# A change to a kernel

A Trainium2 kernel in raw Bass. Each change is traced through the code before it is run; then its result is given, and at the end why.

## The inputs

The reference program's inputs, by name, type and shape:

~~~text
x: float32 [3125, 128]
src: int32 [53125]
dst: int32 [53125]
edge_attr_32: float32 [53125, 32]
L0_gnn_Wq: float32 [128, 128]
L0_gnn_bq: float32 [128]
L0_gnn_Wk: float32 [128, 128]
L0_gnn_bk: float32 [128]
L0_gnn_Wv: float32 [128, 128]
L0_gnn_bv: float32 [128]
L0_gnn_We: float32 [32, 8]
L0_gnn_be: float32 [8]
L0_gnn_Wo: float32 [128, 128]
L0_gnn_bo: float32 [128]
L1_gnn_W: float32 [128, 128]
L1_gnn_b: float32 [128]
~~~

## The kernel

This version passes the check below. Parts that the changes do not touch are left out, as marked.

~~~python
from contextlib import ExitStack
import numpy as np
import concourse.bass as bass
from concourse import mybir
F32 = mybir.dt.float32
BF16 = mybir.dt.bfloat16
F16 = mybir.dt.float16
I32 = mybir.dt.int32
ALU = mybir.AluOpType
ACT = mybir.ActivationFunctionType
AX_X = mybir.AxisListType.X
P = 128
# ... lines 13 to 16 left out
T = 13
GE = P * T
GROUPS = -(-E // GE)
H = 8
DH = 16
D = 128
EF = 32
C = H * (DH + 1)
HT = H * T
# ... lines 26 to 29 left out
HI, LO = 50, 64
PCH = 5
CH = [(0, 4), (4, 8), (8, 12), (12, 13)]
NCH = len(CH)
# ... lines 34 to 36 left out
        self.nc, self.eng, self.sem, self.base, self.k = nc, eng, sem, base, 0
# ... lines 38 to 47 left out
def wait_apart(eng, sem, value, passed):
    if not isinstance(value, int):
        value = eng.to_reg(value)
    eng.wait_ge(*passed)
    eng.wait_ge(sem, value)
NA = 11
# ... lines 54 to 81 left out
def build(nc, x, src_t, dst_t, dst_before, dst_after, dst_first, dst_run, src_run, attr, wqkv, bqkv, we, be, wo, bo, w1t, b1,
# ... lines 83 to 93 left out
    with ExitStack() as ctx:
        def sb(name, shape, dt=F32):
            return ctx.enter_context(nc.sbuf_tensor(name, shape, dt))
        def pb(name, shape, dt=F32):
            return ctx.enter_context(nc.psum_tensor(name, shape, dt))
        def sem(name):
            return ctx.enter_context(nc.semaphore(name))
        ident = sb("ident", [P, P])
        iota = sb("iota", [P, P])
        imj = sb("imj", [P, P])
# ... lines 104 to 128 left out
        fwd_reset8 = sb("fwd_reset8", [P, GROUPS, H, T])
        bwd_reset8 = sb("bwd_reset8", [P, GROUPS, H, T])
        fwd_mask = sb("fwd_mask", [P, GROUPS, T])
        bwd_mask = sb("bwd_mask", [P, GROUPS, T])
        part_reset = sb("part_reset", [P, 2, GROUPS])
        part_rows = sb("part_rows", [2 * GROUPS, P], BF16)
# ... lines 135 to 140 stand in the diff
        oh_hi = sb("oh_hi", [P, 2, HI, T], BF16)
        rep_hi = sb("rep_hi", [P, LO, T], BF16)
        nloc = sb("nloc", [P, GROUPS, T])
        oh_lo = sb("oh_lo", [P, 2, LO, T], BF16)
        xt = sb("xt", [P, NT, D + 1])
        xn = sb("xn", [P, 4, D])
# ... lines 147 to 155 left out
        qwin = sb("qwin", [P, 2, D])
        xwin = sb("xwin", [P, 2, D + 1])
        kv = sb("kv", [P, 2, T, 2 * D])
        S = sb("S", [P, 2, T, P])
        ST = sb("ST", [P, 2, T, P])
# ... lines 161 to 213 left out
        oh_keys = [ST[:].rearrange("p a t e -> p (a t e)").bitcast(BF16),
# ... lines 215 to 220 left out
        b1d = ST[:].rearrange("p a t e -> p (a t e)")[:, 0:NT * D].rearrange("p (n d) -> p n d", d=D)
# ... lines 222 to 230 left out
        same_dst, same_src, far_dst, dst_rep, src_rep = [ST[:, 0, i, :] for i in range(5)]
        sc_rep = S[:, 0, 0:H, :]
        sc_seen = S[:, 1, 0:H, :]
        e_wv = wv[:, 0, :]
        e_attr = attr_s[0:EF, 0, 3, :]
        e_idx = sb("e_idx", [P, 2], I32)
        e_ids = sb("e_ids", [P, 2])
# ... lines 238 to 250 stand in the diff
        p_c2 = ps_b[:, 416:416 + H]
        p_rc = ps_c[:, 0:C + 1]
        p_fb = ps_c[:, 256:256 + H]
        s_in = sem("s_in")
        s_w = sem("s_w")
# ... lines 256 to 263 left out
        s_base = sem("s_base")
# ... lines 265 to 268 left out
        s_dlocb = [sem(f"s_dlocb{i}") for i in range(2)]
# ... lines 270 to 280 left out
        s_oh = sem("s_oh")
        s_hist = sem("s_hist")
        s_od = sem("s_od")
        s_idx = sem("s_idx")
        s_attr = [sem(f"s_attr{i}") for i in range(2)]
        s_qwin = [sem(f"s_qwin{i}") for i in range(2)]
        s_xwin = [sem(f"s_xwin{i}") for i in range(2)]
        s_kv = [[sem(f"s_kv{i}_{c}") for c in range(NCH)] for i in range(2)]
        s_S = sem("s_S")
        s_Sa = sem("s_Sa")
# ... lines 291 to 296 stand in the diff
        s_bias = sem("s_bias")
        s_sc = sem("s_sc")
        s_v1 = sem("s_v1")
        s_v1T = sem("s_v1T")
        s_cf = sem("s_cf")
# ... lines 302 to 331 left out
        s_dA = sem("s_dA")
# ... lines 333 to 359 left out
        (s_e_blank, s_e_init, s_e_idx, s_e_attr, s_e_rep, s_e_repT, s_e_bias, s_e_sc, s_e_scT, s_e_z, s_e_exp, s_e_wv,
         s_e_sum, s_e_new, s_e_own) = (s_stp, s_st, s_qt, s_prod, s_bias, s_sc, s_v1, s_v1T, s_cf, s_cfT, s_v2, s_v2T,
# ... lines 362 to 374 left out
        sum_banks = [ps_r, ps_q[0]]
        count_banks = [ps_q[0], ps_q[1], ps_s[0], ps_s[1], ps_b, ps_c, ps_f]
        turned = [ps_f, ps_c]
        def h1_of(i):
            bank = [ps_q[0], ps_q[1], ps_s[0], ps_s[1], ps_b, ps_r, turned[1]][i // 4]
            return bank[:, i % 4 * D:(i % 4 + 1) * D]
        def known(g):
            return isinstance(g, int)
# ... lines 383 to 386 left out
        def _(sp):
            for c in range(NT // PCH):
                rows = slice(PCH * c, PCH * c + PCH)
                sp.dma_start(xt[:, rows, 0:D], node_rows(x)[:, rows, :]).then_inc(s_xin[c], 16)
            for dst, src in ((wqkv_s[:], wqkv), (bqkv_s[:], bqkv.partition_broadcast(P)), (ident[:], ident_in)):
                sp.dma_start(dst, src).then_inc(s_w, 16)
            for dst, src in ((iota[:], iota_in), (imj[:], imj_in),
# ... lines 394 to 405 left out
            for c in range(NT // PCH):
                sp.wait_ge(s_qkv, PCH * (c + 1))
                rows = slice(PCH * c, PCH * c + PCH)
                sp.dma_start(node_rows(q_tab)[:, rows, :], qkv[:, c % 2, :, 0:D]).then_inc(s_tab[c % 2], 16)
                sp.dma_start(node_rows(kv_tab)[:, rows, :], qkv[:, c % 2, :, D:3 * D]).then_inc(s_tab[c % 2], 16)
# ... lines 411 to 416 left out
            sp.wait_ge(s_base, 1)
            sp.wait_ge(s_tab[0], 32 * 3)
            sp.wait_ge(s_tab[1], 32 * 2)
            sp.wait_ge(s_dloc_st, 16)
            def base_of(g):
                return sp.value_load(base_i[0:1, g:g + 1] if known(g) else base_i[0:1, bass.ds(g, 1)],
# ... lines 423 to 429 stand in the diff
                if not (known(g) and g < 2):
                    wait_apart(sp, s_bias, g - 1, (s_base, 1))
                sp.dma_start(attr_s[:, b, 0:3, :],
# ... lines 433 to 439 stand in the diff
                sp.dma_start(qwin[:, b, :], q_tab[bass.ds(w, P), :]).then_inc(s_qwin[b], 16)
            def load_nodes(g, b):
                w = base_of(g)
                if not (known(g) and g < 2):
                    wait_apart(sp, s_x2, 2 * g - 2, (s_base, 1))
                sp.dma_start(xwin[:, b, 0:D], x[bass.ds(w, P), :]).then_inc(s_xwin[b], 16)
            def store_nodes(g, b):
                w = base_of(g)
                wait_apart(sp, s_x2, 2 * g + 2, (s_base, 1))
                if not (known(g) and g == 0):
                    wait_apart(sp, s_x2st, 16 * g, (s_base, 1))
# ... lines 451 to 467 stand in the diff
                sp.wait_ge(s_od_st, 16)
                sp.dma_start(od_t[:], od_tab.rearrange("(p n) o -> p (n o)", n=NT)).then_inc(s_odl, 16)
                store_nodes(GROUPS - 1, 1)
                sp.wait_ge(s_x2st, 16 * GROUPS)
                sp.wait_ge(s_pad, 16)
            with sp.Else():
# ... lines 474 to 477 left out
                with sp.Fori(0, TILES) as k:
                    wait_apart(sp, s_e_idx, 2 * k + 2, (s_base, 1))
# ... lines 480 to 483 left out
                with sp.Fori(0, NT) as n:
                    sp.dma_start(e_old, state_tab[bass.ds(n * P, P), :]).then_inc(s_n_got, 16)
                    sp.dma_start(e_kv[:, 0:D], x[bass.ds(n * P, P), :]).then_inc(s_n_got, 16)
                    wait_apart(sp, s_n_x2, 2 * n + 2, (s_base, 1))
                    sp.dma_start(x2_tab[bass.ds(n * P, P), :], x2[:, 0, :]).then_inc(s_n_put, 16)
                    wait_apart(sp, s_n_put, 16 * n + 16, (s_base, 1))
                sp.dma_start(od_t[:], od_tab.rearrange("(p n) o -> p (n o)", n=NT)).then_inc(s_odl, 16)
            for c in range(NT // PCH):
                rows = slice(PCH * c, PCH * c + PCH)
                sp.dma_start(xt[:, rows, :], node_rows(x2_tab)[:, rows, :]).then_inc(s_x2l[c], 16)
            sp.wait_ge(s_dinv, 1)
            sp.dma_start(dinv_tab.rearrange("(p n) o -> p (n o)", n=NT), dinv_t[:]).then_inc(s_dvst, 16)
            for c in range(NT // PCH):
                rows = slice(PCH * c, PCH * c + PCH)
                sp.wait_ge(s_hs, PCH * (c + 1))
                sp.dma_start(node_rows(hs_tab)[:, rows, :], hs_t[:, rows, :]).then_inc(s_hsst, 16)
            sp.wait_ge(s_dvst, 16)
            def load_window(g, b):
                w = base_of(g)
                if not (known(g) and g < 2):
                    wait_apart(sp, s_y1, g - 1, (s_base, 1))
                sp.dma_start(xwin[:, b, 0:D], x2_tab[bass.ds(w, P), 0:D]).then_inc(s_xw1[b], 16)
                sp.dma_start(xwin[:, b, D:D + 1], dinv_tab[bass.ds(w, P), :]).then_inc(s_xw1[b], 16)
            def store_out(g, b):
                w = base_of(g)
                wait_apart(sp, s_y1, g + 1, (s_base, 1))
                if not (known(g) and g == 0):
                    wait_apart(sp, s_yst, 16 * g, (s_base, 1))
                sp.dma_start(out[bass.ds(w, P), :], y_out[:, b, :]).then_inc(s_yst, 16)
            with sp.If_eq(in_order, 1):
                load_window(0, 0)
                load_window(1, 1)
                with sp.Fori(1, GROUPS // 2) as n:
# ... lines 517 to 522 left out
            with sp.Else():
# ... lines 524 to 527 left out
                def node_tile(n, rows=P):
# ... lines 529 to 531 left out
                    wait_apart(sp, s_n_y1, n + 1, (s_base, 1))
                    sp.dma_start(out[bass.ds(n * P, rows), :], y_out[0:rows, 0, :]).then_inc(s_n_put1, 16)
                    wait_apart(sp, s_n_put1, 16 * n + 16, (s_base, 1))
                with sp.Fori(0, NT - 1) as n:
# ... lines 536 to 538 left out
        def _(pool):
# ... lines 540 to 544 left out
            def gather(g, b):
# ... lines 546 to 548 left out
                for c, (t0, t1) in enumerate(CH):
                    for t in range(t0, t1):
# ... lines 551 to 554 left out
            with pool.If_eq(in_order, 1):
                gather(0, 0)
                gather(1, 1)
                with pool.Fori(1, GROUPS // 2) as n:
                    gather(2 * n, 0)
                    gather(2 * n + 1, 1)
            with pool.Else():
                pool.wait_ge(s_e_init, 16 * (NT + 1))
                with pool.Fori(0, TILES) as k:
                    wait_apart(pool, s_e_idx, 2 * k + 2, (s_tab[0], 32 * 3))
                    for i, (rows, tab, j) in enumerate(((e_query, q_tab, 0), (e_kv, kv_tab, 1), (e_old, state_tab, 0),
                                                        (e_od[:, 0:1], od_tab, 1))):
                        pool.indirect_dma_start(out=rows, out_offset=None, in_=tab, in_offset=at(j)).then_inc(s_e_got[i], 16)
# ... lines 568 to 580 left out
            with pool.If_eq(in_order, 1):
                gather1(0, 0)
                gather1(1, 1)
                with pool.Fori(1, DG // 2) as m:
                    gather1(2 * m, 0)
                    gather1(2 * m + 1, 1)
            with pool.Else():
                pool.wait_ge(s_e_init1, 16 * NT)
                with pool.Fori(0, TILES) as k:
# ... lines 590 to 597 left out
        def _(dve):
# ... lines 599 to 634 left out
            def qkv_tile(i):
# ... lines 636 to 639 left out
                V.tensor_tensor(qkv[:, c % 2, i % PCH, :], ps_q[i % 2][:, 0:3 * D], bqkv_s[:],
# ... lines 641 to 649 left out
            def structure(i):
# ... lines 651 to 656 left out
                if i == 4:
                    V.tensor_copy(base_i[:], base_f[:]).then_inc(s_base, 1)
# ... lines 659 to 698 left out
            pre.mark(V.tensor_tensor(part_reset[:, 0, :], dst_i[:, :, T - 1], before_i[:], ALU.not_equal))
            pre.mark(V.tensor_tensor(part_reset[:, 1, :], dst_i[:, :, 0], after_i[:], ALU.not_equal))
            pre.mark(V.tensor_tensor(fwd_reset[:, :, 1:], dst_i[:, :, 1:], dst_i[:, :, :-1], ALU.not_equal))
            pre.mark(V.memset(fwd_reset[:, :, 0:1], 1.0))
            pre.mark(V.tensor_tensor(bwd_reset[:, :, :-1], dst_i[:, :, 1:], dst_i[:, :, :-1], ALU.not_equal))
            pre.mark(V.memset(bwd_reset[:, :, T - 1:T], 1.0))
# ... lines 705 to 710 stand in the diff
            pre.mark(V.tensor_scalar(fwd_mask[:], fwd_mask[:], BIG, None, ALU.mult))
            pre.then(V.tensor_scalar(bwd_mask[:], bwd_mask[:], BIG, None, ALU.mult))
            def col(tile, g):
                return tile[:, g:g + 1] if known(g) else tile[:, bass.ds(g, 1)]
            def col3(tile, g):
                return (tile[:, g:g + 1, :] if known(g) else tile[:, bass.ds(g, 1), :]).rearrange("p g t -> p (g t)")
            def shift_matrix(g, b, used, ready):
                if not (known(g) and g < 2):
                    dve.wait_ge(used, g - 1)
                V.tensor_scalar(shift[:, b, :], imj[:], col(delta, g), None, ALU.is_equal).then_inc(ready, 1)
# ... lines 721 to 732 stand in the diff
            V.tensor_copy(part_rows[0:GROUPS, :], ps_b[0:GROUPS, 0:P]).then_inc(s_partrow, 1)
            V.tensor_copy(part_rows[GROUPS:, :], ps_b[GROUPS:2 * GROUPS, 0:P][:, ::-1]).then_inc(s_partrow, 1)
            pre.mark(V.tensor_copy(iota_b[:], iota[:]))
            pre.mark(V.tensor_copy(rep_hi[:], iota[:, 0:LO].unsqueeze(2).to_broadcast([P, LO, T])))
            pre.then(V.tensor_scalar(part_i, src_i[:], 6, None, ALU.logical_shift_right))
            pre.then(V.tensor_copy(hi_f[:], part_i))
            pre.then(V.tensor_scalar(part_i, src_i[:], LO - 1, None, ALU.bitwise_and))
            pre.then(V.tensor_copy(lo_f[:], part_i))
            pre.mark(V.memset(od_s[:], 0.0))
            dve.wait_ge(s_reset8, 2 * H)
            dve.wait_ge(s_line, 16)
            def source_one_hots(g, b, parts=(0, 1)):
                if 0 in parts and not (known(g) and g < 2):
                    dve.wait_ge(s_hist, g - 1)
                for i in parts:
                    oh, part, m = ((oh_hi, hi_f, HI), (oh_lo, lo_f, LO))[i]
                    V.tensor_tensor(oh[:, b], col3(part, g).unsqueeze(1).to_broadcast([P, m, T]),
                                    rep_hi[:, 0:m, :], ALU.is_equal).then_inc(s_oh, 1)
            def add_counts(g):
# ... lines 752 to 758 stand in the diff
                return (tile[:, g:g + 1] if known(g) else tile[:, bass.ds(g, 1)]).rearrange("p g h t -> p (g h t)")
            def lines(g):
                return (line[:, g:g + 1, :] if known(g) else line[:, bass.ds(g, 1), :]).rearrange("p g t -> p (g t)")
            def mask8(tile, g):
                return col3(tile, g).unsqueeze(1).to_broadcast([P, H, T])
            def scores(g, b, st, more):
                def product(c):
                    t0, t1 = CH[c]
                    w = t1 - t0
                    dve.wait_ge(s_kv[b][c], 16 * w * ((g - b) // 2 + 1) if known(g) else (g + (2 - b)) * (8 * w))
                    dve.wait_ge(s_qt, NCH * g + c + 1)
# ... lines 770 to 776 stand in the diff
                    st.mark(V.tensor_reduce(sc[:, :, t0:t1].rearrange("p h t -> p t h"),
                                            prod[:, c % 2, 0:t1 - t0, :].rearrange("p t (h d) -> p t h d", d=DH),
                                            AX_X, ALU.add))
                product(0)
                for c in range(NCH):
                    if c + 1 < NCH:
# ... lines 783 to 786 left out
                V.tensor_tensor(sc[:], sc[:], p_bias.rearrange("p (t h) -> p h t", h=H), ALU.add).then_inc(s_sc, 1)
                if more:
                    source_one_hots(g + 1, 1 - b, (0,))
                dve.wait_ge(s_sc, g + 1)
                V.tensor_tensor_scan(out=flat(f1), data0=reset8(fwd_reset8, g), data1=flat(sc), initial=BIG,
                                     op0=ALU.add, op1=ALU.max).then_inc(s_v1, 1)
                if more:
# ... lines 794 to 807 left out
            def first_row(g, st):
                if not (known(g) and g == 0):
                    dve.wait_ge(s_rc, g)
                st.mark(V.tensor_scalar(isf[:], iota[0:H, :], col(ofirst[0:H], g), None, ALU.is_equal))
# ... lines 812 to 832 left out
            def combine(g, b, st, edges, more, next_st):
# ... lines 834 to 836 left out
                if more:
                    shift_matrix(g + 2, b, s_rc, s_S)
                st.sync()
                st.mark(V.tensor_tensor(R[:, b, 0:C].rearrange("p (h e) -> p h e", h=H),
                                        p_rc[:, 0:C].rearrange("p (h e) -> p h e", h=H),
# ... lines 842 to 848 stand in the diff
                    scan_partitions(g + 1, 1 - b, next_st)
                dve.wait_ge(s_R, g + 1)
                r3 = R[:, b, 0:C].rearrange("p (h e) -> p h e", h=H)
                st.mark(V.tensor_scalar(rden[:].unsqueeze(2), r3[:, :, DH:DH + 1], 1e-10, None, ALU.add))
                if edges:
# ... lines 854 to 858 left out
            def new_rows(g, b):
# ... lines 860 to 863 left out
                V.tensor_tensor(x2[:, b, 0:D], ps_f[:, D:2 * D], xwin[:, b, 0:D], ALU.add).then_inc(s_x2, 1)
# ... lines 865 to 869 left out
            def step(g, b, edges=True, nodes=True, more=True, far=True):
                A = Steps(nc, dve, s_dA, NA * g)
                B = Steps(nc, dve, s_dB, NB * (g - 1))
                if edges:
                    scores(g, b, A, more)
                if nodes:
                    combine(g - 1, 1 - b, B, edges, edges and more, A)
                    B.check(NB)
                else:
                    scan_partitions(g, b, A)
# ... lines 880 to 887 stand in the diff
                    scan_partitions_back(g, b, A)
                    shifted(g, b, A)
# ... lines 890 to 896 stand in the diff
            source_one_hots(0, 0)
            def tile_ids(k, st, idx_ready, rep_ready):
                V.tensor_copy(e_idx[:, 0:1], dst_i[:].rearrange("p g t -> p (g t)")[:, bass.ds(k, 1)]).then_inc(idx_ready, 1)
                V.tensor_copy(e_idx[:, 1:2], src_i[:].rearrange("p g t -> p (g t)")[:, bass.ds(k, 1)]).then_inc(idx_ready, 1)
                dve.wait_ge(idx_ready, 2 * k + 2)
# ... lines 902 to 904 left out
            def edge_tile(k):
# ... lines 906 to 908 left out
                st.mark(V.tensor_scalar(same_dst, ps_s[0][:, 0:P], e_ids[:, 0:1], None, ALU.is_equal))
                st.then(V.tensor_scalar(same_src, ps_s[0][:, P:2 * P], e_ids[:, 1:2], None, ALU.is_equal))
# ... lines 911 to 919 left out
                for i in range(2):
                    st.then(V.tensor_tensor(sc_seen[:, 4 * i:4 * i + 4, :], ps_q[i][:].rearrange("p (h e) -> p h e", e=P),
# ... lines 922 to 935 left out
                st.mark(V.tensor_tensor(e_new[:, H:H + C], e_new[:, H:H + C], ps_r[:, 0:C], ALU.add))
                st.mark(V.tensor_tensor(e_new[:, H + C:SC], e_old[:, H + C:SC], ps_r[:, C:C + 1], ALU.add))
                st.sync()
                V.tensor_tensor(e_od[:, 1:2], e_od[:, 0:1], ps_r[:, C + 1:C + 2], ALU.add).then_inc(s_e_new, 1)
# ... lines 940 to 942 left out
            def node_tile(n):
# ... lines 944 to 951 left out
                V.tensor_tensor(x2[:, 0, 0:D], ps_f[:, D:2 * D], e_kv[:, 0:D], ALU.add).then_inc(s_n_x2, 1)
                V.tensor_copy(x2[:, 0, D:D + 1], e_old[:, H + C:SC]).then_inc(s_n_x2, 1)
                st.check(NN)
            def edge_tile1(k):
# ... lines 956 to 958 left out
                V.tensor_scalar(same_dst, ps_s[0][:, 0:P], e_ids[:, 0:1], None, ALU.is_equal).then_inc(s_e_same1, 1)
# ... lines 960 to 962 left out
                V.tensor_tensor(e_new[:, 0:D], e_old[:, 0:D], ps_r[:, 0:D], ALU.add).then_inc(s_e_new1, 1)
                dve.wait_ge(s_e_put1, 16 * k + 16)
            def node_tile1(n):
# ... lines 966 to 972 left out
                V.tensor_tensor(nrm[:], ss[:], y_, ALU.mult).then_inc(s_n_norm1, 1)
                dve.wait_ge(s_n_th1, n + 1)
                st.then(V.tensor_scalar(a_, y_, 1e15, th[:], ALU.min, ALU.mult))
                V.scalar_tensor_tensor(out=y_out[:, 0, :], in0=agn[:], scalar=a_, in1=xwin[:, 0, 0:D],
                                       op0=ALU.mult, op1=ALU.add).then_inc(s_n_y1, 1)
# ... lines 978 to 984 stand in the diff
                    step(2 * n, 0)
                    step(2 * n + 1, 1)
                step(GROUPS - 2, 0, far=False)
                step(GROUPS - 1, 1, more=False, far=False)
                step(GROUPS, 0, edges=False)
            with dve.Else():
                dve.wait_ge(s_Sa, NCH - 1)
# ... lines 992 to 996 left out
                with dve.Fori(0, TILES) as k:
                    edge_tile(k)
                with dve.Fori(0, NT) as n:
# ... lines 1000 to 1058 left out
            def shift1(g, b):
                if not (known(g) and g < 2):
                    dve.wait_ge(s_agg1, g - 1)
                V.tensor_scalar(shift[:, b, :], imj[:], col(delta, g), None, ALU.is_equal).then_inc(s_shift1, 1)
            def run_one_hots(n, t):
                if t == 0 and not (known(n) and n == 0):
                    dve.wait_ge(s_cnt, 2 * n)
                V.tensor_scalar(oh_key(t), iota_key, run_col(src_key, n, t), None, ALU.is_equal).then_inc(s_ohr, 1)
                V.tensor_scalar(oh_node[:, t, :], iota_b[:], run_col(src_hi, n, t), None, ALU.is_equal).then_inc(s_ohr, 1)
# ... lines 1068 to 1070 left out
            def out_rows(g, b, more=True, run=None):
# ... lines 1072 to 1082 left out
                if more:
# ... lines 1084 to 1102 left out
            def pair(n, j, more=True, far=True):
                out_rows(2 * n, 0, more=more)
                if far:
                    dve.wait_ge(s_g1[j], 8 * T * (n + 2 - j))
                    set_idx(2 * n + 5, j, s_idx1)
                out_rows(2 * n + 1, 1, more=more, run=n + 2 if far else None)
            with dve.If_eq(in_order, 1):
# ... lines 1110 to 1117 left out
                with dve.Fori(1, DG // 2 - 1) as m:
                    pair(2 * m, 0)
                    pair(2 * m + 1, 1)
                pair(DG - 2, 0, far=False)
                pair(DG - 1, 1, more=False, far=False)
            with dve.Else():
                V.memset(e_new, 0.0).then_inc(s_e_blank1, 1)
                dve.wait_ge(s_e_init1, 16 * NT)
                with dve.Fori(0, TILES) as k:
                    edge_tile1(k)
                with dve.Fori(0, NT) as n:
                    node_tile1(n)
        @block.scalar
        def _(act):
            A = nc.scalar
            for i in range(NT):
# ... lines 1134 to 1136 left out
                A.activation(hT[:, i % 2, :], ps_s[i % 2][:, 0:D], ACT.Relu).then_inc(s_hT, 1)
            act.wait_ge(s_dlocT, TILES // DQ)
            A.copy(dloc_rows[:].rearrange("q c p -> q (c p)"), ps_f[0:DQ, :]).then_inc(s_dlocrow, 1)
            act.wait_ge(s_in, 16 * 18)
            for t in range(T):
                A.copy(be_r[:, t, :], be_s[:]).then_inc(s_ber, 1)
            def one_hots(g, b, chunks):
                if 0 in chunks and not (known(g) and g < 2):
                    act.wait_ge(s_agg, g - 1)
                for c in chunks:
                    t0, t1 = CH[c]
                    for t in range(t0, t1):
                        A.activation(S[:, b, t, :], iota[:], ACT.Abs, bias=nloc[:, g, t:t + 1] if known(g) else
# ... lines 1150 to 1155 stand in the diff
                    act.wait_ge(s_o, g)
                A.copy(agT[:], ps_f[:, 0:D]).then_inc(s_agT, 1)
            def carry_factor(g):
                act.wait_ge(s_dfac, g + 1)
                A.activation(fac[:], dfac[:], ACT.Exp).then_inc(s_fac, 1)
            def weights(g):
                act.wait_ge(s_z, g + 1)
                if not (known(g) and g == 0):
# ... lines 1164 to 1179 stand in the diff
                A.copy(fwd_reset8[:, :, h, :], fwd_reset[:]).then_inc(s_reset8, 1)
# ... lines 1181 to 1191 stand in the diff
                    wait_apart(act, s_e_z, 2 * k + 2, (s_reset, 2))
                    A.activation(e_exp[:], e_exp[:], ACT.Exp).then_inc(s_e_exp, 1)
                with act.Fori(0, NT) as n:
                    wait_apart(act, s_n_agTp, n + 1, (s_reset, 2))
                    A.copy(agT[:], ps_f[:, 0:D]).then_inc(s_n_agT, 1)
            for i in range(NT):
# ... lines 1198 to 1200 left out
                A.activation(hT[:, i % 2, :], turned[i % 2][:, 0:D], ACT.Relu).then_inc(s_h2T, 1)
                if i == 0:
                    act.wait_ge(s_dinv, 1)
                A.activation(b1d[:, i, :], b1_s[:], ACT.Copy, scale=dinv_t[:, i:i + 1]).then_inc(s_b1d, 1)
            act.wait_ge(s_nc, 1)
            A.activation(lnv[:], rat[:], ACT.Ln, bias=1.0).then_inc(s_ln, 1)
            def norm_part(g):
                act.wait_ge(s_norm1, g + 1)
                A.activation(th[:], nrm[:], ACT.Tanh).then_inc(s_th1, 1)
            def one_hots1(n, j):
# ... lines 1211 to 1213 left out
                for t0, t1 in CH:
                    for t in range(t0, t1):
                        A.activation(S[:, j, t, :], iota[:], ACT.Abs, bias=nloc[:, g, t:t + 1] if known(g) else
                                     nloc[:, bass.ds(g, 1), t:t + 1].rearrange("p g t -> p (g t)")).then_inc(s_Sab, 1)
                    act.wait_ge(s_Sab, TA * GROUPS + T * n + t1)
                    A.activation(S[:, j, t0:t1, :], S[:, j, t0:t1, :], ACT.Relu, bias=1.0, scale=-1.0).then_inc(s_S1, 1)
            def count_copies(n, k):
# ... lines 1221 to 1224 left out
                for (h0, h1), bank in zip(BANKS[i0:i1], count_banks[i0:i1]):
                    A.copy(counts[:, h0:h1, :], bank[:, 0:(h1 - h0) * P].rearrange("p (h e) -> p h e", e=P))\
                        .then_inc(s_cntc, 1)
            with act.If_eq(in_order, 1):
# ... lines 1229 to 1232 left out
                def pair(n, j, more=True, far=True):
                    if more:
                        count_copies(n + 1, 0)
                    norm_part(2 * n)
                    if more:
                        count_copies(n + 1, 1)
                    if far:
                        one_hots1(n + 2, j)
                    norm_part(2 * n + 1)
                with act.Fori(0, DG // 2 - 1) as m:
                    pair(2 * m, 0)
                    pair(2 * m + 1, 1)
                pair(DG - 2, 0, far=False)
                pair(DG - 1, 1, more=False, far=False)
            with act.Else():
                with act.Fori(0, NT) as n:
                    wait_apart(act, s_n_z1, n + 1, (s_reset, 2))
                    A.activation(hsq[:, 0, :], agn[:], ACT.Square, accum_out=ss[:]).then_inc(s_n_ss1, 1)
                    wait_apart(act, s_n_norm1, n + 1, (s_reset, 2))
                    A.activation(th[:], nrm[:], ACT.Tanh).then_inc(s_n_th1, 1)
        @block.tensor
        def _(pe):
            M = nc.tensor
            pe.wait_ge(s_w, 16 * 3)
            def turn_tile(i):
# ... lines 1258 to 1260 left out
                M.transpose(ps_s[i % 2][:, 0:D], xn[:, i % 4, :], ident[:]).then_inc(s_xnT, 1)
            turn_tile(0)
            for i in range(NT):
# ... lines 1264 to 1268 left out
                M.matmul(ps_q[i % 2][:, 0:3 * D], hT[:, i % 2, :], wqkv_s[:], start=True, stop=True).then_inc(s_qkvp, 1)
                if i == 15:
                    pe.wait_ge(s_in, 16 * 18)
                    pe.wait_ge(s_faults, 1)
                    M.transpose(ps_b[0:1, 0:P], faults[:], ident[:]).then_inc(s_faultsT, 1)
                if i == NT - 1:
                    pe.wait_ge(s_dloc, 1)
                    for c in range(TILES // DQ):
                        M.transpose(ps_f[0:DQ, c * P:(c + 1) * P],
                                    dloc[:].rearrange("p g t -> p (g t)")[:, c * DQ:(c + 1) * DQ], ident[:]).then_inc(s_dlocT, 1)
            pe.wait_ge(s_part, 1)
            M.transpose(ps_b[0:2 * GROUPS, 0:P], part_reset[:].rearrange("p k g -> p (k g)"), ident[:]).then_inc(s_partT, 1)
            def bias(g, b, parts):
                if 0 in parts:
                    if not (known(g) and g == 0):
                        pe.wait_ge(s_sc, g)
                    M.matmul(p_bias, ones_row[:], be_r[:].rearrange("p t h -> p (t h)"), start=True, stop=False)
                    pe.wait_ge(s_attr[b], 32 * ((g - b) // 2 + 1) if known(g) else (g + (2 - b)) * 16)
                for k in parts:
                    r, w = (P, 4 * H) if k < 3 else (EF, H)
                    mm = M.matmul(p_bias[:, 4 * H * k:4 * H * k + w], attr_s[0:r, b, k, :], we4[0:r, 0:w],
                                  start=False, stop=k == 3)
                if 3 in parts:
                    mm.then_inc(s_bias, 1)
            def query(g, b, chunks):
                if 0 in chunks:
# ... lines 1295 to 1309 stand in the diff
                for t in range(T):
                    mm = M.matmul(ps_r[:, 0:C + 1], S[:, b, t, :], wv[:, t, :], start=(t == 0), stop=(t == T - 1))
# ... lines 1312 to 1344 stand in the diff
                    M.transpose(p_c2, c2[:, 1:P + 1], ident[0:H, 0:H]).then_inc(s_cbT, 1)
                if nodes:
                    pe.wait_ge(s_agT, g)
                    if not (known(g) and g == 1):
                        pe.wait_ge(s_x2, 2 * g - 2)
# ... lines 1350 to 1365 stand in the diff
                    step(2 * n, 0)
                    step(2 * n + 1, 1)
                step(GROUPS - 2, 0)
                step(GROUPS - 1, 1, more=False)
                step(GROUPS, 0, edges=False)
            with pe.Else():
                past = (s_part, 1)
                with pe.Fori(0, TILES) as k:
                    wait_apart(pe, s_e_rep, 2 * k + 2, past)
                    M.transpose(ps_s[0][:, 0:P], dst_rep, ident[:])
                    M.transpose(ps_s[0][:, P:2 * P], src_rep, ident[:]).then_inc(s_e_repT, 1)
                    wait_apart(pe, s_e_attr, 16 * k + 16, past)
                    M.matmul(ps_b[:, 0:H], ones_row[:], be_s[:], start=True, stop=False)
                    M.matmul(ps_b[:, 0:H], e_attr, we4[0:EF, 0:H], start=False, stop=True).then_inc(s_e_bias, 1)
                    wait_apart(pe, s_e_sc, k + 1, past)
                    for h in range(H):
                        mm = M.transpose(ps_q[h // 4][:, h % 4 * P:(h % 4 + 1) * P], sc_rep[:, h, :], ident[:])
                    mm.then_inc(s_e_scT, 1)
                    wait_apart(pe, s_e_wv, 2 * k + 2, past)
                    M.matmul(ps_r[:, 0:C + 1], same_dst, e_wv, start=True, stop=True)
                    M.matmul(ps_r[:, C + 1:C + 2], same_src, e_wv[:, C:C + 1], start=True, stop=True).then_inc(s_e_sum, 1)
                with pe.Fori(0, NT) as n:
                    wait_apart(pe, s_n_agn, n + 1, past)
                    M.transpose(ps_f[:, 0:D], agn[:], ident[:]).then_inc(s_n_agTp, 1)
                    wait_apart(pe, s_n_agT, n + 1, past)
                    M.matmul(ps_f[:, D:2 * D], ones_row[:], bo_s[:], start=True, stop=False)
                    M.matmul(ps_f[:, D:2 * D], agT[:], wo_s[:], start=False, stop=True).then_inc(s_n_o, 1)
            def turn_node(i):
# ... lines 1394 to 1396 left out
                M.transpose(turned[i % 2][:, 0:D], xn[:, i % 4, :], ident[:]).then_inc(s_xn2T, 1)
            turn_node(0)
            for i in range(NT):
# ... lines 1400 to 1402 left out
                M.matmul(h1_of(i), hT[:, i % 2, :], w1_s[:], start=True, stop=True).then_inc(s_h1, 1)
            def count(n):
# ... lines 1405 to 1408 left out
                for (h0, h1), bank in zip(BANKS, count_banks):
                    M.matmul(bank[:, 0:(h1 - h0) * P], zeros_b[:, 0:P], zeros_b[:, 0:(h1 - h0) * P], start=True, stop=False)
                for k, (i0, i1) in enumerate(HALVES):
                    for t in range(T):
                        if k == 0 and t % 4 == 0:
                            pe.wait_ge(s_ohr, 2 * T * n + 2 * min(t + 4, T))
                        for (h0, h1), bank in zip(BANKS[i0:i1], count_banks[i0:i1]):
                            mm = M.matmul(bank[:, 0:(h1 - h0) * P].rearrange("p (h e) -> p h e", e=P)
                                          [:, :, ROW0[t]:ROW0[t] + W],
                                          oh_node[:, t, :], oh_key(t)[:, h0 * W:h1 * W], start=False, stop=t == T - 1)
                    mm.then_inc(s_cnt, 1)
            def carried(g, b):
                pe.wait_ge(s_shift1, g + 1)
                pe.wait_ge(s_R1, g + 1)
                M.matmul(sum_banks[b][:, 0:D], shift[:, b, :], R[:, 1 - b, 0:D], start=False, stop=True).then_inc(s_agg1, 1)
            def counted_sums(n):
                for i in range(NT):
                    if i in (0, BANKS[HALVES[1][0]][0]):
                        pe.wait_ge(s_cntc, len(BANKS) * n + HALVES[0 if i == 0 else 1][1])
                    M.matmul(ps_r[:, 0:D], counts[:, i, :], hs_t[:, i, :], start=(i == 0), stop=False)
                carried(2 * n, 0)
            def gathered_sums(n, j, more=True):
                pe.wait_ge(s_cntc, len(BANKS) * (n + 1) + (1 if more else 0))
                pe.wait_ge(s_S1, NCH * (n + 1))
                pe.wait_ge(s_g1[j], 8 * T * (n + 2 - j))
                for t in range(T):
                    M.matmul(sum_banks[1][:, 0:D], S[:, j, t, :], kv[:, j, t, 0:D], start=(t == 0), stop=False)
                carried(2 * n + 1, 1)
            def pair(n, j, more=True):
                counted_sums(n)
                if more:
                    count(n + 1)
                gathered_sums(n, j, more)
            with pe.If_eq(in_order, 1):
# ... lines 1443 to 1446 left out
                with pe.Fori(1, DG // 2 - 1) as m:
# ... lines 1448 to 1450 left out
                pair(DG - 1, 1, more=False)
            with pe.Else():
                with pe.Fori(0, TILES) as k:
                    wait_apart(pe, s_e_rep1, 2 * k + 2, past)
                    M.transpose(ps_s[0][:, 0:P], dst_rep, ident[:]).then_inc(s_e_repT1, 1)
                    wait_apart(pe, s_e_same1, k + 1, past)
                    wait_apart(pe, s_e_got1[0], 16 * k + 16, past)
                    M.matmul(ps_r[:, 0:D], same_dst, e_kv[:, 0:D], start=True, stop=True).then_inc(s_e_sum1, 1)
def kernel(**inputs):
# ... lines 1460 to 1462 left out
    def filled(v, rows, value=0):
        full = np.full((rows,) + v.shape[1:], value, v.dtype)
# ... lines 1465 to 1473 left out
    before = np.concatenate([np.full(1, -1, np.int32), runs[:-1, T - 1]]).reshape(GROUPS, P).T
    after = np.concatenate([runs[1:, 0], np.full(1, -1, np.int32)]).reshape(GROUPS, P).T
    attr = filled(a["edge_attr_32"], GROUPS * GE).reshape(GROUPS, P, T * EF).transpose(0, 2, 1)
    rows, cols = np.indices((P, P)).astype(np.float32)
    ins = {
# ... lines 1479 to 1491 left out
        "ident_in": np.eye(P, dtype=np.float32), "iota_in": cols, "imj_in": rows - cols,
# ... lines 1493 to 1501 left out
~~~

## The check

Each version is built for the chip and then run in the instruction-level simulator with its race detector on. The run must end, and the outputs must be finite and agree with the reference within bounds. A version can fail by a data race, a semaphore race, a deadlock, NaN or inf, wrong values, a read of memory that it has not written, or a refusal by the build. The simulator fills memory that was never written with NaN and refuses most reads of bytes that still belong to an earlier tile. The race detector takes semaphore waits and drains, with what follows from them, as order. Queue order serves between TensorE's matmuls and transposes, except in the row-tile case below; on another engine it does not order a compute instruction's write after an earlier compute instruction's read, whatever the distance. It also counts as data races, when nothing orders them, two engines on one PSUM bank and 32-partition quadrant, reads included; two matmuls from different row tiles of one tiling mode into one bank and quadrant; and two Pool instructions in which different Q7 cores both read or both write the same 16 partitions, the cores being counted from each operand's start partition. A wait on an engine's compute instruction covers its earlier compute instructions. Most reads of SBUF or PSUM bytes last written under another tensor's name are refused, padding included.

## Change 1, to the kernel above

~~~diff
--- before.py
+++ after.py
@@ -135,6 +135,7 @@
         line = sb("line", [H, 2 * GROUPS, P], BF16)
         dloc_rows = sb("dloc_rows", [DQ, TILES // DQ, P], BF16)
         dloc_b = sb("dloc_b", [P, 2, GE], BF16)
+        nrow = sb("nrow", [P, 1])
         lo_f = sb("lo_f", [P, GROUPS, T], BF16)
         hi_f = sb("hi_f", [P, GROUPS, T], BF16)
         od_s = sb("od_s", [HI, LO])
@@ -238,13 +239,14 @@
         e_sc, e_max = fb, rden
         e_exp = sb("e_exp", [P, 2, H])
         e_od = sb("e_od", [P, 2])
-        ps_q = [pb(f"ps_q{i}", [P, 512]) for i in range(2)]
-        ps_s = [pb(f"ps_s{i}", [P, 512]) for i in range(2)]
+        ps_q = [pb(f"ps_q{i}", [P, 512]) for i in range(NCH)]
+        ps_s = ps_q[2:]
         ps_b = pb("ps_b", [P, 512])
         ps_r = pb("ps_r", [P, 512])
         ps_c = pb("ps_c", [P, 512])
         ps_f = pb("ps_f", [P, 512])
-        p_bias = ps_c[:, 384:384 + HT]
+        p_bias = ps_q[NCH - 1][:, D:D + HT]
+        p_od = ps_r[0:HI, 2 * D:2 * D + LO]
         p_v1 = ps_b[0:H, 128:256]
         p_c1 = ps_b[:, 256:256 + H]
         p_v2 = ps_b[0:H, 288:416]
@@ -291,6 +293,7 @@
         s_Sab = sem("s_Sab")
         s_nloc = sem("s_nloc")
         s_stp = sem("s_stp")
+        s_sta = sem("s_sta")
         s_st = sem("s_st")
         s_qt = sem("s_qt")
         s_prod = sem("s_prod")
@@ -423,7 +426,7 @@
                                      min_val=0, max_val=N - P)
             def load_dloc(g, b):
                 if not (known(g) and g < 2):
-                    wait_apart(sp, s_st, g - 1, (s_base, 1))
+                    wait_apart(sp, s_sta, g - 1, (s_base, 1))
                 sp.dma_start(dloc_b[:, b, :], dloc_tab.rearrange("(g t) p -> g (t p)", t=T)[bass.ds(g, 1), :]
                              .partition_broadcast(P)).then_inc(s_dlocb[b], 16)
             def load_edges(g, b):
@@ -433,7 +436,6 @@
                              attr[bass.ds(g, 1), 0:3 * P, :].rearrange("o (k p) e -> p (o k) e", p=P)).then_inc(s_attr[b], 16)
                 sp.dma_start(attr_s[0:EF, b, 3, :],
                              attr[bass.ds(g, 1), 3 * P:T * EF, :].rearrange("o p e -> p (o e)")).then_inc(s_attr[b], 16)
-                load_dloc(g, b)
                 w = base_of(g)
                 if not (known(g) and g < 2):
                     wait_apart(sp, s_qt, NCH * (g - 1), (s_base, 1))
@@ -451,17 +453,26 @@
                 sp.dma_start(x2_tab[bass.ds(w, P), :], x2[:, b, :]).then_inc(s_x2st, 16)
             in_order = orderly(sp, (s_base, 1))
             with sp.If_eq(in_order, 1):
+                load_dloc(0, 0)
+                load_dloc(1, 1)
                 load_edges(0, 0)
                 load_edges(1, 1)
+                load_dloc(2, 0)
                 load_nodes(0, 0)
                 load_nodes(1, 1)
                 sp.wait_ge(s_zero, 1)
                 sp.dma_start(x2_tab[N:NPAD, :], zero_rows[:]).then_inc(s_pad, 16)
-                with sp.Fori(1, GROUPS // 2) as n:
-                    for b in range(2):
-                        load_edges(2 * n + b, b)
-                        store_nodes(2 * n + b - 2, b)
-                        load_nodes(2 * n + b, b)
+                def turn(g, b, more=True):
+                    if more:
+                        load_dloc(g + 1, 1 - b)
+                    load_edges(g, b)
+                    store_nodes(g - 2, b)
+                    load_nodes(g, b)
+                with sp.Fori(1, GROUPS // 2 - 1) as n:
+                    turn(2 * n, 0)
+                    turn(2 * n + 1, 1)
+                turn(GROUPS - 2, 0)
+                turn(GROUPS - 1, 1, more=False)
                 store_nodes(GROUPS - 2, 0)
                 sp.wait_ge(s_od, GROUPS)
                 sp.dma_start(od_tab.rearrange("(h l) o -> h (l o)", l=LO), od_s[:]).then_inc(s_od_st, 16)
@@ -705,6 +716,7 @@
             pre.mark(V.tensor_tensor(fwd_mask[:], dst_i[:], before_i[:].unsqueeze(2).to_broadcast(GT3), ALU.not_equal))
             pre.then(V.tensor_tensor(bwd_mask[:], dst_i[:], after_i[:].unsqueeze(2).to_broadcast(GT3), ALU.not_equal))
             V.tensor_scalar(nloc[:], dloc[:], -1.0, None, ALU.mult).then_inc(s_nloc, 1)
+            V.tensor_scalar(nrow[:], imj[:, 0:1], -1.0, None, ALU.mult).then_inc(s_nloc, 1)
             V.tensor_scalar(part_reset[:], part_reset[:], BIG, None, ALU.mult).then_inc(s_part, 1)
             V.tensor_scalar(fwd_reset[:], fwd_reset[:], BIG, None, ALU.mult).then_inc(s_reset, 1)
             V.tensor_scalar(bwd_reset[:], bwd_reset[:], BIG, None, ALU.mult).then_inc(s_reset, 1)
@@ -721,12 +733,6 @@
             def edge_one_hots(g, b, ready, t0):
                 V.tensor_tensor(S[:, b, t0:T, :], col3(dloc, g)[:, t0:T].unsqueeze(2).to_broadcast([P, T - t0, P]),
                                 iota[:].unsqueeze(1).to_broadcast([P, T - t0, P]), ALU.is_equal).then_inc(ready, 1)
-            def row_one_hots(g, b):
-                dve.wait_ge(s_dlocb[b], 16 * ((g - b) // 2 + 1) if known(g) else (g + (2 - b)) * 8)
-                if not (known(g) and g < 2):
-                    dve.wait_ge(s_qt, NCH * (g - 1))
-                V.tensor_scalar(ST[:, b].rearrange("p t e -> p (t e)"), dloc_b[:, b, :], imj[:, 0:1], None, ALU.is_equal)\
-                    .then_inc(s_st, 1)
             shift_matrix(0, 0, None, s_S)
             edge_one_hots(0, 0, s_S, TA)
             dve.wait_ge(s_partT, 1)
@@ -752,7 +758,7 @@
                 dve.wait_ge(s_hist, g + 1)
                 if not (known(g) and g == 0):
                     dve.wait_ge(s_od, g)
-                V.tensor_tensor(od_s[:], od_s[:], ps_f[0:HI, 3 * D:3 * D + LO], ALU.add).then_inc(s_od, 1)
+                V.tensor_tensor(od_s[:], od_s[:], p_od, ALU.add).then_inc(s_od, 1)
             def flat(tile):
                 return tile[:].rearrange("p h t -> p (h t)")
             def reset8(tile, g):
@@ -770,7 +776,7 @@
                     if c >= 2:
                         st.sync()
                     V.tensor_tensor(prod[:, c % 2, 0:w, :], kv[:, b, t0:t1, 0:D],
-                                    ps_q[c % 2][:, 0:w * D].rearrange("p (t d) -> p t d", d=D), ALU.mult).then_inc(s_prod, 1)
+                                    ps_q[c][:, 0:w * D].rearrange("p (t d) -> p t d", d=D), ALU.mult).then_inc(s_prod, 1)
                 def per_head(c):
                     t0, t1 = CH[c]
                     dve.wait_ge(s_prod, NCH * g + c + 1)
@@ -842,7 +848,6 @@
                                         fb[:].unsqueeze(2).to_broadcast([P, H, DH + 1]), ALU.mult))
                 if more:
                     edge_one_hots(g + 2, b, s_S, TA)
-                    row_one_hots(g + 2, b)
                 st.sync()
                 V.tensor_tensor(R[:, b, :], R[:, b, :], ps_r[:, 0:C + 1], ALU.add).then_inc(s_R, 1)
                 if edges:
@@ -880,8 +885,8 @@
                     first_row(g, A)
                     shift_matrix(g + 1, 1 - b, s_rc, s_S)
                     edge_one_hots(g + 1, 1 - b, s_S, TA)
-                    row_one_hots(g + 1, 1 - b)
                 if edges:
+                    add_counts(g)
                     backward(g, b, A)
                     if far:
                         set_idx(g + 2, b, s_idx)
@@ -890,7 +895,6 @@
                 if nodes:
                     new_rows(g - 1, 1 - b)
                 if edges:
-                    add_counts(g)
                     factor(g)
                     weigh(g, b)
                     A.check(NA)
@@ -978,7 +982,6 @@
                 st.check(NN1)
             in_order = orderly(dve, (s_tab[0], 32))
             with dve.If_eq(in_order, 1):
-                row_one_hots(0, 0)
                 step(0, 0, nodes=False)
                 step(1, 1)
                 with dve.Fori(1, GROUPS // 2 - 1) as n:
@@ -1150,6 +1153,14 @@
                                      nloc[:, bass.ds(g, 1), t:t + 1].rearrange("p g t -> p (g t)")).then_inc(s_Sab, 1)
                     act.wait_ge(s_Sab, TA * g + t1)
                     A.activation(S[:, b, t0:t1, :], S[:, b, t0:t1, :], ACT.Relu, bias=1.0, scale=-1.0).then_inc(s_Sa, 1)
+            def row_one_hots(g, b):
+                act.wait_ge(s_dlocb[b], 16 * ((g - b) // 2 + 1) if known(g) else (g + (2 - b)) * 8)
+                if not (known(g) and g < 2):
+                    act.wait_ge(s_qt, NCH * (g - 1))
+                rows = ST[:, b].rearrange("p t e -> p (t e)")
+                A.activation(rows, dloc_b[:, b, :], ACT.Abs, bias=nrow[:]).then_inc(s_sta, 1)
+                act.wait_ge(s_sta, g + 1)
+                A.activation(rows, rows, ACT.Relu, bias=1.0, scale=-1.0).then_inc(s_st, 1)
             def agg_copy(g):
                 act.wait_ge(s_agTp, g + 1)
                 if not (known(g) and g == 0):
@@ -1164,16 +1175,20 @@
                     act.wait_ge(s_agg, g)
                 A.activation(wv[:, :, 0:C].rearrange("p t (h e) -> p h t e", e=DH + 1)[:, :, :, DH], z[:], ACT.Exp)\
                     .then_inc(s_p, 1)
-            def step(g, b, nodes=True, more=True):
+            def step(g, b, nodes=True, more=True, far=True):
+                if far:
+                    row_one_hots(g + 2, b)
                 if more:
-                    one_hots(g + 1, 1 - b, (0, 1))
+                    one_hots(g + 1, 1 - b, (0,))
                 if nodes:
                     agg_copy(g - 1)
                 if more:
-                    one_hots(g + 1, 1 - b, (2,))
+                    one_hots(g + 1, 1 - b, (1,))
                 carry_factor(g)
                 weights(g)
-            act.wait_ge(s_nloc, 1)
+                if more:
+                    one_hots(g + 1, 1 - b, (2,))
+            act.wait_ge(s_nloc, 2)
             one_hots(0, 0, (0, 1, 2))
             act.wait_ge(s_reset, 2)
             for h in range(H):
@@ -1181,11 +1196,15 @@
                 A.copy(bwd_reset8[:, :, h, :], bwd_reset[:, :, ::-1]).then_inc(s_reset8, 1)
             in_order = orderly(act, (s_reset, 2))
             with act.If_eq(in_order, 1):
+                row_one_hots(0, 0)
+                row_one_hots(1, 1)
                 step(0, 0, nodes=False)
-                with act.Fori(0, GROUPS // 2 - 1) as n:
+                step(1, 1)
+                with act.Fori(1, GROUPS // 2 - 1) as n:
+                    step(2 * n, 0)
                     step(2 * n + 1, 1)
-                    step(2 * n + 2, 0)
-                step(GROUPS - 1, 1, more=False)
+                step(GROUPS - 2, 0, far=False)
+                step(GROUPS - 1, 1, more=False, far=False)
                 agg_copy(GROUPS - 1)
             with act.Else():
                 with act.Fori(0, TILES) as k:
@@ -1295,15 +1314,22 @@
                     pe.wait_ge(s_qwin[b], 16 * ((g - b) // 2 + 1) if known(g) else (g + (2 - b)) * 8)
                 for c in chunks:
                     t0, t1 = CH[c]
-                    if c == chunks[0]:
+                    if c == 0:
                         pe.wait_ge(s_st, g + 1)
-                    if not (known(g) and g == 0 and c < 2):
-                        pe.wait_ge(s_prod, NCH * g + c - 1)
+                    if not (known(g) and g == 0):
+                        pe.wait_ge(s_prod, NCH * (g - 1) + c + 1)
                     for t in range(t0, t1):
-                        mm = M.matmul(ps_q[c % 2][:, (t - t0) * D:(t - t0 + 1) * D], ST[:, b, t, :], qwin[:, b, :],
+                        mm = M.matmul(ps_q[c][:, (t - t0) * D:(t - t0 + 1) * D], ST[:, b, t, :], qwin[:, b, :],
                                       start=True, stop=True)
                     mm.then_inc(s_qt, 1)
-            def window_sums(g, b, bias_read=True):
+            def histogram(g, b):
+                pe.wait_ge(s_oh, 2 * g + 2)
+                if not (known(g) and g == 0):
+                    pe.wait_ge(s_od, g)
+                for t in range(T):
+                    mm = M.matmul(p_od, oh_hi[:, b, :, t], oh_lo[:, b, :, t], start=(t == 0), stop=(t == T - 1))
+                mm.then_inc(s_hist, 1)
+            def window_sums(g, b):
                 pe.wait_ge(s_wv, g + 1)
                 pe.wait_ge(s_Sa, (NCH - 1) * (g + 1))
                 pe.wait_ge(s_S, 2 * g + 2)
@@ -1312,33 +1338,27 @@
                 mm.then_inc(s_agg, 1)
                 if not (known(g) and g == 0):
                     pe.wait_ge(s_R, g)
-                if bias_read:
-                    pe.wait_ge(s_sc, g + 2)
                 M.matmul(p_rc, shift[:, b, :], R[:, 1 - b, :], start=True, stop=True)
                 pe.wait_ge(s_facd, g + 1)
                 M.matmul(p_fb, isf[:], facd[:], start=True, stop=True).then_inc(s_rc, 1)
             def step(g, b, edges=True, nodes=True, more=True):
                 if edges:
-                    query(g, b, (2, 3))
+                    histogram(g, b)
                 if nodes:
-                    window_sums(g - 1, 1 - b, edges)
+                    window_sums(g - 1, 1 - b)
                 if edges:
-                    pe.wait_ge(s_oh, 2 * g + 2)
-                    if not (known(g) and g == 0):
-                        pe.wait_ge(s_od, g)
-                    for t in range(T):
-                        mm = M.matmul(ps_f[0:HI, 3 * D:3 * D + LO], oh_hi[:, b, :, t], oh_lo[:, b, :, t],
-                                      start=(t == 0), stop=(t == T - 1))
-                    mm.then_inc(s_hist, 1)
                     pe.wait_ge(s_v1, g + 1)
                     M.transpose(p_v1, f1[:, :, T - 1], ident[:]).then_inc(s_v1T, 1)
-                if edges:
+                    if more:
+                        query(g + 1, 1 - b, (0,))
                     wait_apart(pe, s_cf, g + 1, (s_part, 1))
                     M.transpose(p_c1, c1[:, b, 0:P], ident[0:H, 0:H]).then_inc(s_cfT, 1)
                 if nodes:
                     pe.wait_ge(s_agn, g)
                     M.transpose(ps_f[:, 0:D], agn[:], ident[:]).then_inc(s_agTp, 1)
                 if edges:
+                    if more:
+                        query(g + 1, 1 - b, (1,))
                     pe.wait_ge(s_v2, g + 1)
                     M.transpose(p_v2, bx[:, :, 0], ident[:]).then_inc(s_v2T, 1)
                     wait_apart(pe, s_cb, g + 1, (s_part, 1))
@@ -1350,16 +1370,15 @@
                     M.matmul(ps_f[:, D:2 * D], ones_row[:], bo_s[:], start=True, stop=False)
                     M.matmul(ps_f[:, D:2 * D], agT[:], wo_s[:], start=False, stop=True).then_inc(s_o, 1)
                 if edges and more:
-                    query(g + 1, 1 - b, (0,))
-                    bias(g + 1, 1 - b, (0, 1))
-                    query(g + 1, 1 - b, (1,))
-                    bias(g + 1, 1 - b, (2, 3))
+                    query(g + 1, 1 - b, (2,))
+                    bias(g + 1, 1 - b, (0, 1, 2, 3))
+                    query(g + 1, 1 - b, (3,))
             pe.wait_ge(s_ber, T)
             pe.wait_ge(s_dlocrow, 1)
             in_order = orderly(pe, (s_part, 1))
             with pe.If_eq(in_order, 1):
                 bias(0, 0, (0, 1, 2, 3))
-                query(0, 0, (0, 1))
+                query(0, 0, (0, 1, 2, 3))
                 step(0, 0, nodes=False)
                 step(1, 1)
                 with pe.Fori(1, GROUPS // 2 - 1) as n:
~~~

### Trace

1. Hunks in diff order.
- `nrow` [P,1] is added in SBUF.
- `ps_q` becomes four banks, and `ps_s = ps_q[2:]` names the last two.
- `p_bias` moves to `ps_q[3]` columns 128:232. `p_od` is columns 256:320 of `ps_r`, where the histogram used to sit in `ps_f`.
- `s_sta` is a new semaphore.
- `load_dloc` waits on `s_sta`, leaves `load_edges`, and runs one group ahead through `turn`; two turns are peeled.
- DVE writes `nrow` with a second `s_nloc` increment.
- DVE loses `row_one_hots` in four places. `add_counts` reads `p_od` and moves in front of `backward`. `product` reads `ps_q[c]`.
- ACT gains `row_one_hots` (Abs, then Relu, into ST), waits `s_nloc` 2, and has a reordered `step` and new loop bounds.
- PE: `query` uses `ps_q[c]` with new `s_prod` waits; `histogram` goes first in `step`; `window_sums` loses the `s_sc` wait; queries and bias are spread differently.

2. PSUM space: 4 `ps_q` plus b, r, c, f make 8 banks, all that a partition has. `p_bias` ends at 128+104=232, and chunk 3 is one t in columns 0:128, so the two are disjoint. `p_od` ends at 320 and `ps_r` sums use 0:137. SBUF grows by one [P,1] tile.

3. Can PE and DVE meet in bank `ps_q[3]`? For group g, PE issues bias(g), then query(g,(3,)).
- bias(g) begins with `pe.wait_ge(s_sc, g)`, the add that reads `p_bias` for g-1. Product(3) of g-1 lies earlier on DVE, so that wait covers it too.
- query chunk 3 waits `s_prod` 4(g-1)+4.
- On the reader side, product(3) waits `s_qt` 4g+4, which only query chunk 3 raises, after bias. The `p_bias` add follows product(3). PE's next write there is bias(g+1), behind `s_sc` g+1.
- Group 0: bias(0,0,...), then `query(0, 0, (0, 1, 2, 3))`, same order.

Accumulation: the bias parts are now contiguous, and query 3 starts after them. The Trainium skill's PSUM page says a first matmul clears bits over the bank, not data, so the finished bias survives.

4. Banks 0 to 2. query(g+1,c) waits `s_prod` 4g+c+1, exactly the product that read bank c for g: for g=0, values 1, 2, 3, 4. In the first trip, group 0 has no wait. Banks 2 and 3 were last read by ACT's Relu from `ps_s`; `pe.wait_ge(s_ber, T)` is met by ACT instructions issued after those reads. Banks 0 and 1 were read by `qkv_tile`; `s_part`, raised later on DVE, comes before.

5. `ps_r` sharing. Could `add_counts(g)` read `p_od` while window_sums(g-1) writes the same bank? PE step g does histogram(g), then window_sums(g-1). `add_counts(g)` waits `s_hist` g+1, which comes before window_sums, so that wait alone is too weak. On DVE, however, combine(g-1) precedes it, and `shift_matrix(g + 2, b, s_rc, s_S)`, called there with group g-1, waits `s_rc` g; that is raised at the end of window_sums(g-1). At g = GROUPS-1, `more` is false and that wait drops out. There combine still consumes `p_rc`, with its waits in left-out lines 834 to 836. The printed consumer of `p_rc` in `R` cannot be right without the `s_rc` count or that of a later PE instruction, which the passing code needs equally for its data.

6. The opposite direction in `ps_r`. histogram(g) waits `s_od` g, from add_counts(g-1). Combine(g-2), with its `s_R` read of `ps_r`, is earlier on DVE in step g-1, so it is covered. window_sums(g-1) waits `s_wv` g from weigh(g-1), which follows add_counts(g-1). The last step, with edges false, has window_sums(GROUPS-1) behind `s_wv` GROUPS, which also covers add_counts(GROUPS-1). window_sums starts a new group in the bank, clearing bits only; the histogram's data stays for the later read.

7. Removed `s_sc` wait and `ps_c`. It guarded `p_bias` in that bank. What remains there is `p_rc` and `p_fb`; their rewrite follows `s_R`, raised after the reads of the previous group in combine. `ps_f` without the histogram: the transpose of agn(g-1) waits `s_agn` g, raised on DVE after new_rows(g-2) read the bank, and `s_o` matmuls follow `s_agT`, ACT's read.

8. ACT one-hots: values. `imj` is rows minus cols, so `imj[:,0:1]` is p and `nrow` is -p. Abs(dloc-p), then Relu(1-that), gives 1 at equality and 0 for other integers, as `is_equal` did. `nrow` is written by DVE, which reads `imj` before the unguarded `shift_matrix(0, 0, None, s_S)`; no wait for `imj` is printed between 699 and that line, so it is already guarded. ACT waits `s_nloc` 2. Between Abs and Relu stands `act.wait_ge(s_sta, g + 1)`.

9. ST and `dloc_b` reuse.
- row_one_hots(G) waits `s_qt` 4(G-1): queries 0 to G-2 done, G-2 being the previous user of slot b.
- query(G,0) waits `s_st` G+1.
- load_dloc(G) waits `s_sta` G-1, so Abs(G-2) has read the slot; Relu does not read it.
- Counts in `s_dlocb`: G=2 and G=3 need 32, the second load of each slot. Load 2 follows `s_sta` 1, after ACT passed the first wait, so increments are not mixed.

Whether left-out lines 215 to 230 put a preliminary DVE temporary such as `part_i` into ST cannot be seen.

10. Loop bounds.
- SP: loads 0, 1, 2 before; turn(2) loads dloc 3; the last trip, turn(GROUPS-3), loads GROUPS-2; turn(GROUPS-2) loads GROUPS-1; turn(GROUPS-1) loads none. Stores run g-2 up to GROUPS-3, then the two printed.
- ACT: rows 0 and 1, then step g makes g+2; step GROUPS-3 makes GROUPS-1, and `far=False` stops it.
- `one_hots` chunks still go 0, 1, 2, so `s_Sab` counts hold.

11. Deadlock, first trip. SP's load_dloc(2,0) waits `s_sta` 1, from ACT's row 0, fed by the already issued load 0. ACT step 0 row 2 waits `s_qt` 4, from PE's initial query. PE step 0: histogram(0) needs `source_one_hots(0, 0)`; query(1,0) needs `s_st` 2 from ACT's initial row 1 and `s_prod` 1. query(1,3) needs `s_prod` 4. ACT step 1 row 3 needs `s_qt` 8 from there, and dloc 3 from turn(2), whose predecessors need no later step.

12. Deadlock, middle trip g. ACT row(g+2) needs dloc(g+2) from turn(g+1), behind store_nodes(g-2), which needs new_rows(g-2) in DVE step g-1; that needs agg_copy(g-2) in ACT step g-1, earlier on ACT. It also needs `s_qt` 4(g+1), at the end of PE step g-1. PE query(g+1,0) in step g needs `s_st` g+2 from ACT step g-1 and qwin from turn(g+1), both depending on earlier steps. histogram(g) ahead of window_sums needs `s_oh` 2g+2, whose group-g parts belong to DVE step g-1 (the second part is in left-out lines), and `s_od` g. DVE scores(g) needs queries ended in PE step g-1. No cycle appears.

13. ST later. DVE's `oh_key` writes follow `s_qt` of the last group, hence ACT's last Relu. ACT's own `b1d` writes come after `s_dinv`.

14. Weighing. The riskiest new access is `p_bias` beside chunk 3 in `ps_q[3]`; `pe.wait_ge(s_sc, g)` and `dve.wait_ge(s_qt, NCH * g + c + 1)` close it. The remaining doubt is in left-out aliases of ST and the last combine's wait. A pass is forecast; if it fails, a data race comes first.

Verdict before the run: it passes the check (chance of passing: 82 in 100).

### Result

The version passed the check. It also gave the right result on a Trainium2 chip.

## Why change 1 passed

A near version failed with a data race:

~~~text
PsumBankConflict: PSUM bank conflict (core 0): DVE READ(ps_q3) and the earlier PE WRITE(ps_q3) both use PSUM bank 3, partitions 0-31, and nothing orders them: the earlier instruction is PE instruction #108 and engine DVE is only synchronized with PE instructions through #104.
Prior Instruction I-5216 :  PE Matmult out=[dt.float32@ps_q3_set+192:[[512, 128], [1, 32]]] in=[dt.float32@we4_set:[[32, 128], [1, 32]], dt.float32@attr_s_set+768:[[1024, 128], [1, 128]]] start_tensor_calc=False stop_tensor_calc=False tile_size=(128, 128) tile_position=(0, 0) 
[cut]
~~~

From that version to this one:

~~~diff
--- before.py
+++ after.py
@@ -437,5 +437,4 @@
                 sp.dma_start(attr_s[0:EF, b, 3, :],
                              attr[bass.ds(g, 1), 3 * P:T * EF, :].rearrange("o p e -> p (o e)")).then_inc(s_attr[b], 16)
-                load_dloc(g, b)
                 w = base_of(g)
                 if not (known(g) and g < 2):
@@ -455,15 +454,24 @@
             in_order = orderly(sp, (s_base, 1))
             with sp.If_eq(in_order, 1):
+                load_dloc(0, 0)
+                load_dloc(1, 1)
                 load_edges(0, 0)
                 load_edges(1, 1)
+                load_dloc(2, 0)
                 load_nodes(0, 0)
                 load_nodes(1, 1)
                 sp.wait_ge(s_zero, 1)
                 sp.dma_start(x2_tab[N:NPAD, :], zero_rows[:]).then_inc(s_pad, 16)
-                with sp.Fori(1, GROUPS // 2) as n:
-                    for b in range(2):
-                        load_edges(2 * n + b, b)
-                        store_nodes(2 * n + b - 2, b)
-                        load_nodes(2 * n + b, b)
+                def turn(g, b, more=True):
+                    if more:
+                        load_dloc(g + 1, 1 - b)
+                    load_edges(g, b)
+                    store_nodes(g - 2, b)
+                    load_nodes(g, b)
+                with sp.Fori(1, GROUPS // 2 - 1) as n:
+                    turn(2 * n, 0)
+                    turn(2 * n + 1, 1)
+                turn(GROUPS - 2, 0)
+                turn(GROUPS - 1, 1, more=False)
                 store_nodes(GROUPS - 2, 0)
                 sp.wait_ge(s_od, GROUPS)
@@ -1363,6 +1371,7 @@
                     M.matmul(ps_f[:, D:2 * D], agT[:], wo_s[:], start=False, stop=True).then_inc(s_o, 1)
                 if edges and more:
-                    query(g + 1, 1 - b, (2, 3))
+                    query(g + 1, 1 - b, (2,))
                     bias(g + 1, 1 - b, (0, 1, 2, 3))
+                    query(g + 1, 1 - b, (3,))
             pe.wait_ge(s_ber, T)
             pe.wait_ge(s_dlocrow, 1)
~~~

The easiest place to break is bank `ps_q[3]`, which now holds both query chunk 3 (columns 0:128) and `p_bias` (128:232). Disjoint columns do not help: by the stated check and the PSUM skill page, two engines may not use one bank and quadrant unordered. The only wait on a PE semaphore printed in DVE's `product(3)` is `dve.wait_ge(s_qt, NCH * g + c + 1)`; the `s_kv` wait beside it is for a DMA. That count covers the bias matmuls only because `bias(g + 1, 1 - b, (0, 1, 2, 3))` is issued before `query(g + 1, 1 - b, (3,))`, and a wait on a PE instruction covers its earlier ones.

The near version issued `query(g + 1, 1 - b, (2, 3))` first, so `s_qt` could be reached with the bias still to come. Its message names PE #108, a write at `ps_q3_set+192` from `attr_s_set+768`. 192 = 128 + 32·2, so it is the bias matmul of k=2, with b=1. DVE was synchronized only through #104. Four instructions on from chunk 3's last matmul (opener, k=0, 1, 2) gives exactly 108. The DVE instruction is cut off; likely it is `product(3)`.

The other direction is closed by `pe.wait_ge(s_sc, g)`: the next bias waits for the add that reads `p_bias`, which follows `product(3)` on DVE.

The trace in hindsight. The forecast was right. Step 3 decided it: it put bias before query chunk 3 and tied `product(3)` to `s_qt` 4g+4, the order whose reversal failed in the near version. Step 5 closed the last group's `p_od` read by inference from left-out lines of `combine`, step 8 assumed `imj` was already guarded, and step 9 left the aliases of ST open. The pass shows that none of these faults the simulated run, without showing which line guards each; the chip run adds a right result.

To carry over. When two matmul groups are moved into one PSUM bank, check that the waits the reader's engine has passed cover every PE write to that bank and quadrant that is not itself held behind the read, not only the writes to the columns being read.
